# A change to a kernel

A Trainium2 kernel in Tile. Each change is traced through the code before it is run; then its result is given, and at the end why.

## The inputs

The reference program's inputs, by name, type and shape:

~~~text
x: float32 [2, 1024, 256]
cond_1024: float32 [2, 256]
L0_cond_Wx: float32 [256, 1024]
L0_cond_Wh: float32 [256, 1024]
L0_cond_b: float32 [1024]
L1_cond_W_router: float32 [8, 512]
L1_cond_router_bias: float32 [8]
L1_cond_s_w1: float32 [2, 512, 256]
L1_cond_s_w3: float32 [2, 512, 256]
L1_cond_s_w2: float32 [2, 256, 512]
L1_cond_r_w1: float32 [8, 256, 256]
L1_cond_r_w2: float32 [8, 256, 256]
~~~

## The kernel

This version passes the check below.

~~~python
from contextlib import ExitStack
import concourse.bass as bass
import concourse.tile as tile
from concourse import mybir
from concourse.masks import make_identity
from concourse._compat import with_exitstack
F32 = mybir.dt.float32
AF = mybir.ActivationFunctionType
ALU = mybir.AluOpType
AX = mybir.AxisListType
PSUM = bass.MemoryType.PSUM
P = 128
N = 2
T = 1024
D = 256
K = D // P
Q = 4
ROWS = P // Q
TB = ROWS // N
E = 8
HR = 256
NS = 2
HS = 512
TOP_K = 2
TOK = 512
SUB = TOK // P
NBLK = N * T // TOK
NTILE = N * T // P
@with_exitstack
def lstm_moe_kernel(
    ctx: ExitStack,
    tc: tile.TileContext,
    xT: bass.AP,
    condT: bass.AP,
    wx: bass.AP,
    wh: bass.AP,
    b: bass.AP,
    wrT: bass.AP,
    rbias: bass.AP,
    s_w1T: bass.AP,
    s_w3T: bass.AP,
    s_w2T: bass.AP,
    r_w1T: bass.AP,
    r_w2T: bass.AP,
    out: bass.AP,
):
    nc = tc.nc
    const = ctx.enter_context(tc.tile_pool(name="const", bufs=1))
    wx_sb = const.tile([P, K, 4 * D], F32, name="wx_sb")
    wh_sb = const.tile([P, K, 4 * D], F32, name="wh_sb")
    cond_sb = const.tile([P, K, N], F32, name="cond_sb")
    xT_sb = const.tile([P, K, T, N], F32, name="xT_sb")
    b_sb = const.tile([P, 4 * D], F32, name="b_sb")
    one_sb = const.tile([P, ROWS], F32, name="one_sb")
    nc.vector.memset(b_sb, 0.0)
    nc.vector.memset(one_sb, 0.0)
    nc.vector.memset(one_sb[0:1, :], 1.0)
    xT_v = xT.rearrange("(k p) t n -> p k t n", p=P)
    nc.sync.dma_start(out=b_sb[0:1, :], in_=b)
    nc.sync.dma_start(out=cond_sb, in_=condT.rearrange("(k p) n -> p k n", p=P))
    for k in range(K):
        nc.sync.dma_start(out=wx_sb[:, k, :], in_=wx[k * P : (k + 1) * P, :])
        nc.scalar.dma_start(out=wh_sb[:, k, :], in_=wh[k * P : (k + 1) * P, :])
    for q in range(4):
        for k in range(K):
            cols = slice(q * T // 4, (q + 1) * T // 4)
            nc.sync.dma_start(out=xT_sb[:, k, cols, :], in_=xT_v[:, k, cols, :])
    wr_sb = const.tile([P, 2 * K, E], F32, name="wr_sb")
    rb_sb = const.tile([P, E], F32, name="rb_sb")
    w1_sb = const.tile([P, K, NS * HS], F32, name="w1_sb")
    w3_sb = const.tile([P, K, NS * HS], F32, name="w3_sb")
    w2_sb = const.tile([P, NS * HS // P, D], F32, name="w2_sb")
    r1_sb = const.tile([P, K, E * HR], F32, name="r1_sb")
    r2_sb = const.tile([P, E * HR // P, D], F32, name="r2_sb")
    nc.sync.dma_start(out=wr_sb, in_=wrT.rearrange("(k p) e -> p k e", p=P))
    nc.sync.dma_start(out=rb_sb, in_=rbias.to_broadcast([P, E]))
    nc.sync.dma_start(out=w1_sb, in_=s_w1T.rearrange("(k p) f -> p k f", p=P))
    nc.sync.dma_start(out=w3_sb, in_=s_w3T.rearrange("(k p) f -> p k f", p=P))
    nc.sync.dma_start(out=w2_sb, in_=s_w2T.rearrange("(c p) d -> p c d", p=P))
    nc.sync.dma_start(out=r1_sb, in_=r_w1T.rearrange("(k p) f -> p k f", p=P))
    nc.sync.dma_start(out=r2_sb, in_=r_w2T.rearrange("(c p) d -> p c d", p=P))
    ident = const.tile([P, P], F32, name="ident")
    make_identity(nc, ident)
    x2T = const.tile([P, K, N, T], F32, name="x2T")
    with tc.tile_pool(name="gates_ps", bufs=2, space=PSUM) as gates_ps, tc.tile_pool(
        name="step", bufs=3
    ) as stepp:
        SLOT = K * ROWS
        DIAG = SLOT + N
        hs, diags = [], []
        for i in range(2):
            flat = const.tile([P, TB * DIAG], F32, name=f"h{i}")
            nc.gpsimd.memset(flat, 0.0)
            hs.append(
                flat[:, : TB * SLOT].rearrange("p (u k r) -> p u k r", k=K, r=ROWS)
            )
            diags.append(flat.rearrange("p (u s) -> p u s", s=DIAG))
        def h_at(t):
            return hs[t // TB % 2][:, t % TB]
        def h_cols(t):
            u = t % TB
            return h_at(t)[:, :, N * u : N * (u + 1)]
        def project(grp):
            ps = gates_ps.tile([P, 4, K, 32], F32, name="ps")
            for k in range(-1, K):
                for q in range(Q):
                    cols = slice(q * D, (q + 1) * D)
                    nc.tensor.matmul(
                        ps[q * ROWS : (q + 1) * ROWS],
                        one_sb if k < 0 else xT_sb[:, k, grp * TB : (grp + 1) * TB, :],
                        b_sb[:, cols] if k < 0 else wx_sb[:, k, cols],
                        start=(k < 0),
                        stop=False,
                        skip_group_check=True,
                    )
            return ps
        def residual(grp, u0, u1):
            t0 = grp * TB - 1
            for n in range(N):
                h_n = diags[grp % 2][:, u0:u1, n : n + ROWS + 1 : ROWS]
                nc.gpsimd.tensor_add(
                    x2T[:, :, n, t0 + u0 : t0 + u1],
                    xT_sb[:, :, t0 + u0 : t0 + u1, n],
                    h_n.rearrange("p u k -> p k u"),
                )
        nc.vector.tensor_copy(h_cols(0), cond_sb)
        c_prev = stepp.tile([P, K, N], F32, name="c_new")
        nc.vector.memset(c_prev, 0.0)
        nxt = project(0)
        for t in range(T):
            grp, u = divmod(t, TB)
            if u == 0:
                ps = nxt
            for k in range(K):
                for q in range(Q):
                    nc.tensor.matmul(
                        ps[q * ROWS : (q + 1) * ROWS],
                        h_at(t)[:, k, :],
                        wh_sb[:, k, q * D : (q + 1) * D],
                        start=False,
                        stop=(u == TB - 1 and k == K - 1),
                        skip_group_check=True,
                    )
            if u == 0 and t + TB < T:
                nxt = project(grp + 1)
            gT = stepp.tile([P, 4, K, ROWS], F32, name="gT")
            nc.vector.transpose(
                gT.rearrange("p a k r -> p (a k r)"), ps.rearrange("p a k j -> p (a k j)")
            )
            rows = slice(N * u, N * (u + 1))
            sig = stepp.tile([P, 3, K, N], F32, name="sig")
            g = stepp.tile([P, K, N], F32, name="g")
            nc.scalar.activation(sig, gT[:, 0:3, :, rows], AF.Sigmoid)
            nc.scalar.activation(g, gT[:, 3, :, rows], AF.Tanh)
            fc = stepp.tile([P, K, N], F32, name="fc")
            nc.vector.tensor_mul(fc, sig[:, 1], c_prev)
            ig = stepp.tile([P, K, N], F32, name="ig")
            nc.vector.tensor_mul(ig, sig[:, 0], g)
            c_new = stepp.tile([P, K, N], F32, name="c_new")
            nc.vector.tensor_add(c_new, fc, ig)
            tanh_c = stepp.tile([P, K, N], F32, name="tanh_c")
            nc.scalar.activation(tanh_c, c_new, AF.Tanh)
            nc.vector.tensor_mul(h_cols(t + 1), sig[:, 2], tanh_c)
            c_prev = c_new
            if u == TB - 1:
                residual(grp, 1 if grp == 0 else 0, TB)
        residual(T // TB, 0, 1)
    x2 = x2T.rearrange("p k n t -> p k (n t)")
    out_v = out.rearrange("n t d -> (n t) d")
    gate = const.tile([P, NTILE, E], F32, name="gate")
    with tc.tile_pool(name="route", bufs=1) as route, tc.tile_pool(
        name="route_ps", bufs=1, space=PSUM
    ) as route_ps:
        cond_b = route.tile([P, K, N, P], F32, name="cond_b")
        nc.vector.tensor_copy(
            cond_b, cond_sb.unsqueeze(3).to_broadcast([P, K, N, P])
        )
        lg = route_ps.tile([P, NTILE, E], F32, name="lg")
        for i in range(NTILE):
            n = i * P // T
            for k in range(2 * K):
                lhs = x2[:, k, i * P : (i + 1) * P] if k < K else cond_b[:, k - K, n, :]
                nc.tensor.matmul(
                    lg[:, i, :], lhs, wr_sb[:, k, :], start=(k == 0), stop=(k == 2 * K - 1)
                )
        def big(name):
            return route.tile([P, NTILE, E], F32, name=name)
        def small(name):
            return route.tile([P, NTILE], F32, name=name)
        def wide(a):
            return a.unsqueeze(2).to_broadcast([P, NTILE, E])
        rev = route.tile([P, E], F32, name="rev")
        nc.gpsimd.iota(
            rev,
            pattern=[[-1, E]],
            base=E,
            channel_multiplier=0,
            allow_small_or_imprecise_dtypes=True,
        )
        rev_w = rev.unsqueeze(1).to_broadcast([P, NTILE, E])
        s = big("s")
        nc.scalar.activation(s, lg, AF.Sigmoid)
        sel = big("sel")
        nc.vector.tensor_tensor(
            sel, s, rb_sb.unsqueeze(1).to_broadcast([P, NTILE, E]), ALU.add
        )
        hots = []
        for j in range(TOP_K):
            m = small(f"m{j}")
            nc.vector.tensor_reduce(m, sel, AX.X, ALU.max)
            eq = big(f"eq{j}")
            nc.vector.tensor_tensor(eq, sel, wide(m), ALU.is_equal)
            pos = big(f"pos{j}")
            nc.vector.tensor_tensor(pos, eq, rev_w, ALU.mult)
            first = small(f"first{j}")
            nc.vector.tensor_reduce(first, pos, AX.X, ALU.max)
            hot = big(f"hot{j}")
            nc.vector.tensor_tensor(hot, pos, wide(first), ALU.is_equal)
            hots.append(hot)
            if j + 1 < TOP_K:
                left = big(f"left{j}")
                nc.vector.scalar_tensor_tensor(left, hot, -3.0e38, sel, ALU.mult, ALU.add)
                sel = left
        hot = big("hot")
        nc.vector.tensor_add(hot, hots[0], hots[1])
        picked = big("picked")
        nc.vector.tensor_mul(picked, hot, s)
        den = small("den")
        nc.vector.tensor_reduce(den, picked, AX.X, ALU.add)
        ok = small("ok")
        nc.vector.tensor_scalar(ok, den, 1e-9, None, ALU.is_gt)
        den_e = small("den_e")
        nc.vector.tensor_scalar(den_e, den, 1e-9, None, ALU.add)
        rec = small("rec")
        nc.vector.reciprocal(rec, den_e)
        rec_ok = small("rec_ok")
        nc.vector.tensor_mul(rec_ok, rec, ok)
        even = small("even")
        nc.vector.tensor_scalar(even, ok, -1.0 / TOP_K, 1.0 / TOP_K, ALU.mult, ALU.add)
        scaled = big("scaled")
        nc.vector.tensor_tensor(scaled, picked, wide(rec_ok), ALU.mult)
        evened = big("evened")
        nc.vector.tensor_tensor(evened, hot, wide(even), ALU.mult)
        nc.vector.tensor_add(gate, scaled, evened)
    with tc.tile_pool(name="hidden", bufs=2) as hidden, tc.tile_pool(
        name="work", bufs=3
    ) as work, tc.tile_pool(name="up_ps", bufs=4, space=PSUM) as up_ps, tc.tile_pool(
        name="down_ps", bufs=3, space=PSUM
    ) as down_ps:
        for blk in range(NBLK):
            toks = slice(blk * TOK, (blk + 1) * TOK)
            h_s = hidden.tile([P, NS * HS // P, TOK], F32, name="h_s")
            for c in range(NS * HS // P):
                cols = slice(c * P, (c + 1) * P)
                up = up_ps.tile([P, TOK], F32, name="up")
                for k in range(K):
                    nc.tensor.matmul(
                        up, w1_sb[:, k, cols], x2[:, k, toks], start=(k == 0), stop=(k == K - 1)
                    )
                val = up_ps.tile([P, TOK], F32, name="up")
                for k in range(K):
                    nc.tensor.matmul(
                        val, w3_sb[:, k, cols], x2[:, k, toks], start=(k == 0), stop=(k == K - 1)
                    )
                act = work.tile([P, TOK], F32, name="act")
                nc.scalar.activation(act, up, AF.Silu)
                nc.vector.tensor_mul(h_s[:, c, :], act, val)
            h_r = hidden.tile([P, E * HR // P, TOK], F32, name="h_r", bufs=1)
            for c in range(E * HR // P):
                cols = slice(c * P, (c + 1) * P)
                up = up_ps.tile([P, TOK], F32, name="up")
                for k in range(K):
                    nc.tensor.matmul(
                        up, r1_sb[:, k, cols], x2[:, k, toks], start=(k == 0), stop=(k == K - 1)
                    )
                nc.scalar.activation(h_r[:, c, :], up, AF.Gelu)
            for j in range(SUB):
                i = blk * SUB + j
                cols = slice(j * P, (j + 1) * P)
                acc = work.tile([P, D], F32, name="acc")
                ps_s = down_ps.tile([P, D], F32, name="down")
                for c in range(NS * HS // P):
                    nc.tensor.matmul(
                        ps_s, h_s[:, c, cols], w2_sb[:, c, :], start=(c == 0), stop=(c == NS * HS // P - 1)
                    )
                nc.vector.tensor_scalar(acc, ps_s, 1.0 / NS, None, ALU.mult)
                for e in range(E):
                    ps_r = down_ps.tile([P, D], F32, name="down")
                    for h in range(HR // P):
                        c = e * (HR // P) + h
                        nc.tensor.matmul(
                            ps_r, h_r[:, c, cols], r2_sb[:, c, :], start=(h == 0), stop=(h == HR // P - 1)
                        )
                    nc.vector.scalar_tensor_tensor(
                        acc, ps_r, gate[:, i, e : e + 1], acc, ALU.mult, ALU.add
                    )
                ps_x = down_ps.tile([P, D], F32, name="down")
                x_kqj = ps_x.rearrange("p (q k j) -> p k q j", q=Q, k=K)
                for k in range(K):
                    nc.tensor.transpose(
                        x_kqj[:, k], x2[:, k, i * P : (i + 1) * P], ident
                    )
                res = work.tile([P, D], F32, name="res")
                nc.vector.scalar_tensor_tensor(
                    res, acc, 1.0 / (NS + TOP_K), ps_x, ALU.mult, ALU.add
                )
                nc.sync.dma_start(out=out_v[i * P : (i + 1) * P, :], in_=res)
def kernel(
    x,
    cond_1024,
    L0_cond_Wx,
    L0_cond_Wh,
    L0_cond_b,
    L1_cond_W_router,
    L1_cond_router_bias,
    L1_cond_s_w1,
    L1_cond_s_w3,
    L1_cond_s_w2,
    L1_cond_r_w1,
    L1_cond_r_w2,
):
    import numpy as np
    import concourse.bacc as bacc
    from concourse.bass_utils import run_bass_kernel_spmd
    def units(w):
        w = np.asarray(w)
        return w.reshape(Q, K, ROWS, -1).swapaxes(0, 1).reshape(w.shape)
    def gates(w):
        w = np.asarray(w)
        return w.reshape(-1, 4, Q, D // Q).swapaxes(1, 2).reshape(w.shape)
    def up(w):
        return units(np.asarray(w).transpose(2, 0, 1).reshape(D, -1))
    def down(w):
        return np.asarray(w).transpose(0, 2, 1).reshape(-1, D)
    wr = np.asarray(L1_cond_W_router).T
    ins = {
        "xT": units(np.asarray(x).transpose(2, 1, 0)),
        "condT": units(np.asarray(cond_1024).T),
        "wx": gates(units(L0_cond_Wx)),
        "wh": gates(units(L0_cond_Wh)),
        "b": gates(np.asarray(L0_cond_b).reshape(1, -1)),
        "wrT": np.concatenate([units(wr[:D]), units(wr[D:])]),
        "rbias": np.asarray(L1_cond_router_bias).reshape(1, -1),
        "s_w1T": up(L1_cond_s_w1),
        "s_w3T": up(L1_cond_s_w3),
        "s_w2T": down(L1_cond_s_w2),
        "r_w1T": up(L1_cond_r_w1),
        "r_w2T": down(L1_cond_r_w2),
    }
    nc = bacc.Bacc("TRN2", target_bir_lowering=False, num_devices=1)
    arrays, args = {}, []
    for name, a in ins.items():
        a = np.ascontiguousarray(a)
        arrays[f"in_{name}_dram"] = a
        args.append(
            nc.dram_tensor(
                f"in_{name}_dram", a.shape, mybir.dt.from_np(a.dtype), kind="ExternalInput"
            ).ap()
        )
    args.append(nc.dram_tensor("out_dram", (N, T, D), F32, kind="ExternalOutput").ap())
    with tile.TileContext(nc) as tc:
        with tc.manual_schedule():
            lstm_moe_kernel(tc, *args)
    r = run_bass_kernel_spmd(nc, [arrays], core_ids=[0])
    return r.results[0]["out_dram"]
~~~

## The check

Each version is built for the chip and then run in the instruction-level simulator with its race detector on. The run must end, and the outputs must be finite and agree with the reference within bounds. A version can fail by a data race, a semaphore race, a deadlock, NaN or inf, wrong values, a read of memory that it has not written, or a refusal by the build. The simulator fills memory that was never written with NaN and refuses most reads of bytes that still belong to an earlier tile. Tile gives a tile its slot at its first write; tiles of one tag take their slots in the order in which the code first writes them, while other ready work may be reordered; a deadlock over slots is found when the kernel is built. The race detector takes semaphore waits and drains, with what follows from them, as order. Queue order serves between TensorE's matmuls and transposes, except in the row-tile case below; on another engine it does not order a compute instruction's write after an earlier compute instruction's read, whatever the distance. It also counts as data races, when nothing orders them, two engines on one PSUM bank and 32-partition quadrant, reads included; two matmuls from different row tiles of one tiling mode into one bank and quadrant; and two Pool instructions in which different Q7 cores both read or both write the same 16 partitions, the cores being counted from each operand's start partition. A wait on an engine's compute instruction covers its earlier compute instructions. Most reads of SBUF or PSUM bytes last written under another tensor's name are refused, padding included.

## Change 1, to the kernel above

~~~diff
--- before.py
+++ after.py
@@ -1,3 +1,4 @@
+from collections import deque
 from contextlib import ExitStack
 import concourse.bass as bass
 import concourse.tile as tile
@@ -5,6 +6,7 @@
 from concourse.masks import make_identity
 from concourse._compat import with_exitstack
 F32 = mybir.dt.float32
+BF16 = mybir.dt.bfloat16
 AF = mybir.ActivationFunctionType
 ALU = mybir.AluOpType
 AX = mybir.AxisListType
@@ -22,10 +24,28 @@
 NS = 2
 HS = 512
 TOP_K = 2
-TOK = 512
-SUB = TOK // P
-NBLK = N * T // TOK
-NTILE = N * T // P
+GROUPS = [128] * 7 + [64] * 2
+KEEP_BUSY = 0
+OUT_SCALE = 1.0 / (NS + TOP_K)
+RSQRT2 = 0.7071067811865476
+class Fill:
+    def __init__(self):
+        self.pe, self.act, self.dve = deque(), deque(), deque()
+        self.step = 0
+    def add(self, queue, cost, fn, lag):
+        queue.append((self.step + lag, cost, fn))
+    def to_act(self, cost, fn, lag=0):
+        self.add(self.act, cost, fn, lag)
+    def to_dve(self, cost, fn, lag=1):
+        self.add(self.dve, cost, fn, lag)
+    def run(self, queue, budget):
+        while queue and queue[0][0] <= self.step and queue[0][1] <= budget:
+            _, cost, fn = queue.popleft()
+            budget -= cost
+            fn()
+    def run_pe(self, count):
+        for _ in range(min(count, len(self.pe))):
+            self.pe.popleft()()
 @with_exitstack
 def lstm_moe_kernel(
     ctx: ExitStack,
@@ -79,232 +99,331 @@
     nc.sync.dma_start(out=w2_sb, in_=s_w2T.rearrange("(c p) d -> p c d", p=P))
     nc.sync.dma_start(out=r1_sb, in_=r_w1T.rearrange("(k p) f -> p k f", p=P))
     nc.sync.dma_start(out=r2_sb, in_=r_w2T.rearrange("(c p) d -> p c d", p=P))
+    SHARED = OUT_SCALE / NS
     ident = const.tile([P, P], F32, name="ident")
     make_identity(nc, ident)
-    x2T = const.tile([P, K, N, T], F32, name="x2T")
-    with tc.tile_pool(name="gates_ps", bufs=2, space=PSUM) as gates_ps, tc.tile_pool(
-        name="step", bufs=3
-    ) as stepp:
-        SLOT = K * ROWS
-        DIAG = SLOT + N
-        hs, diags = [], []
-        for i in range(2):
-            flat = const.tile([P, TB * DIAG], F32, name=f"h{i}")
-            nc.gpsimd.memset(flat, 0.0)
-            hs.append(
-                flat[:, : TB * SLOT].rearrange("p (u k r) -> p u k r", k=K, r=ROWS)
-            )
-            diags.append(flat.rearrange("p (u s) -> p u s", s=DIAG))
-        def h_at(t):
-            return hs[t // TB % 2][:, t % TB]
-        def h_cols(t):
-            u = t % TB
-            return h_at(t)[:, :, N * u : N * (u + 1)]
-        def project(grp):
-            ps = gates_ps.tile([P, 4, K, 32], F32, name="ps")
-            for k in range(-1, K):
-                for q in range(Q):
-                    cols = slice(q * D, (q + 1) * D)
-                    nc.tensor.matmul(
-                        ps[q * ROWS : (q + 1) * ROWS],
-                        one_sb if k < 0 else xT_sb[:, k, grp * TB : (grp + 1) * TB, :],
-                        b_sb[:, cols] if k < 0 else wx_sb[:, k, cols],
-                        start=(k < 0),
-                        stop=False,
-                        skip_group_check=True,
-                    )
-            return ps
-        def residual(grp, u0, u1):
-            t0 = grp * TB - 1
-            for n in range(N):
-                h_n = diags[grp % 2][:, u0:u1, n : n + ROWS + 1 : ROWS]
-                nc.gpsimd.tensor_add(
-                    x2T[:, :, n, t0 + u0 : t0 + u1],
-                    xT_sb[:, :, t0 + u0 : t0 + u1, n],
-                    h_n.rearrange("p u k -> p k u"),
+    ident_s = const.tile([P, P], F32, name="ident_s")
+    nc.vector.tensor_scalar(ident_s, ident, 1.0 / SHARED, None, ALU.mult)
+    rev = const.tile([P, E], F32, name="rev")
+    nc.gpsimd.iota(
+        rev,
+        pattern=[[-1, E]],
+        base=E,
+        channel_multiplier=0,
+        allow_small_or_imprecise_dtypes=True,
+    )
+    x2T = const.tile([P, K, T, N], F32, name="x2T")
+    gates_ps = ctx.enter_context(tc.tile_pool(name="gates_ps", bufs=2, space=PSUM))
+    fill_ps = ctx.enter_context(tc.tile_pool(name="fill_ps", bufs=4, space=PSUM))
+    lg_ps = ctx.enter_context(tc.tile_pool(name="lg_ps", bufs=1, space=PSUM))
+    stepp = ctx.enter_context(tc.tile_pool(name="step", bufs=3))
+    hidden = ctx.enter_context(tc.tile_pool(name="hidden", bufs=1))
+    work = ctx.enter_context(tc.tile_pool(name="work", bufs=3))
+    route = ctx.enter_context(tc.tile_pool(name="route", bufs=2))
+    fill = Fill()
+    if KEEP_BUSY:
+        busy_ps = ctx.enter_context(tc.tile_pool(name="busy_ps", bufs=1, space=PSUM))
+        busy_w = const.tile([P, P], BF16, name="busy_w")
+        busy_x = const.tile([P, 512], BF16, name="busy_x")
+        nc.vector.memset(busy_w, 1.0)
+        nc.vector.memset(busy_x, 1.0)
+        busy = busy_ps.tile([P, 512], F32, name="busy")
+    cond_lg = const.tile([P, E], F32, name="cond_lg")
+    x2 = x2T.rearrange("p k t n -> p k (t n)")
+    out_tn = out.rearrange("n t d -> t n d")
+    def condition_scores():
+        cond_b = const.tile([P, K, P // N, N], F32, name="cond_b")
+        nc.vector.tensor_copy(
+            cond_b, cond_sb.unsqueeze(2).to_broadcast([P, K, P // N, N])
+        )
+        lg = lg_ps.tile([P, 2, E], F32, name="lg")
+        for k in range(K):
+            nc.tensor.matmul(
+                lg[:, 0, :], cond_b[:, k].rearrange("p s n -> p (s n)"), wr_sb[:, K + k, :],
+                start=(k == 0), stop=(k == K - 1),
+            )
+        nc.vector.tensor_copy(cond_lg, lg[:, 0, :])
+    def experts(t0, S):
+        W = N * S
+        NT = W // P
+        mov = [x2[:, k, N * t0 : N * t0 + W] for k in range(K)]
+        st = {}
+        def lhs(k, i):
+            return toks(mov[k], i)
+        def toks(a, i):
+            return a[:, i * P : (i + 1) * P]
+        def scores(i):
+            if i == 0:
+                st["lg"] = lg_ps.tile([P, 2, E], F32, name="lg")
+            for k in range(K):
+                nc.tensor.matmul(
+                    st["lg"][:, i, :], lhs(k, i), wr_sb[:, k, :],
+                    start=(k == 0), stop=(k == K - 1),
                 )
-        nc.vector.tensor_copy(h_cols(0), cond_sb)
-        c_prev = stepp.tile([P, K, N], F32, name="c_new")
-        nc.vector.memset(c_prev, 0.0)
-        nxt = project(0)
-        for t in range(T):
-            grp, u = divmod(t, TB)
-            if u == 0:
-                ps = nxt
-            for k in range(K):
-                for q in range(Q):
-                    nc.tensor.matmul(
-                        ps[q * ROWS : (q + 1) * ROWS],
-                        h_at(t)[:, k, :],
-                        wh_sb[:, k, q * D : (q + 1) * D],
-                        start=False,
-                        stop=(u == TB - 1 and k == K - 1),
-                        skip_group_check=True,
-                    )
-            if u == 0 and t + TB < T:
-                nxt = project(grp + 1)
-            gT = stepp.tile([P, 4, K, ROWS], F32, name="gT")
-            nc.vector.transpose(
-                gT.rearrange("p a k r -> p (a k r)"), ps.rearrange("p a k j -> p (a k j)")
-            )
-            rows = slice(N * u, N * (u + 1))
-            sig = stepp.tile([P, 3, K, N], F32, name="sig")
-            g = stepp.tile([P, K, N], F32, name="g")
-            nc.scalar.activation(sig, gT[:, 0:3, :, rows], AF.Sigmoid)
-            nc.scalar.activation(g, gT[:, 3, :, rows], AF.Tanh)
-            fc = stepp.tile([P, K, N], F32, name="fc")
-            nc.vector.tensor_mul(fc, sig[:, 1], c_prev)
-            ig = stepp.tile([P, K, N], F32, name="ig")
-            nc.vector.tensor_mul(ig, sig[:, 0], g)
-            c_new = stepp.tile([P, K, N], F32, name="c_new")
-            nc.vector.tensor_add(c_new, fc, ig)
-            tanh_c = stepp.tile([P, K, N], F32, name="tanh_c")
-            nc.scalar.activation(tanh_c, c_new, AF.Tanh)
-            nc.vector.tensor_mul(h_cols(t + 1), sig[:, 2], tanh_c)
-            c_prev = c_new
-            if u == TB - 1:
-                residual(grp, 1 if grp == 0 else 0, TB)
-        residual(T // TB, 0, 1)
-    x2 = x2T.rearrange("p k n t -> p k (n t)")
-    out_v = out.rearrange("n t d -> (n t) d")
-    gate = const.tile([P, NTILE, E], F32, name="gate")
-    with tc.tile_pool(name="route", bufs=1) as route, tc.tile_pool(
-        name="route_ps", bufs=1, space=PSUM
-    ) as route_ps:
-        cond_b = route.tile([P, K, N, P], F32, name="cond_b")
-        nc.vector.tensor_copy(
-            cond_b, cond_sb.unsqueeze(3).to_broadcast([P, K, N, P])
-        )
-        lg = route_ps.tile([P, NTILE, E], F32, name="lg")
-        for i in range(NTILE):
-            n = i * P // T
-            for k in range(2 * K):
-                lhs = x2[:, k, i * P : (i + 1) * P] if k < K else cond_b[:, k - K, n, :]
-                nc.tensor.matmul(
-                    lg[:, i, :], lhs, wr_sb[:, k, :], start=(k == 0), stop=(k == 2 * K - 1)
-                )
+            if i == NT - 1:
+                fill.to_dve(0.2, add_condition)
         def big(name):
-            return route.tile([P, NTILE, E], F32, name=name)
+            return route.tile([P, NT, E], F32, name=name)
         def small(name):
-            return route.tile([P, NTILE], F32, name=name)
+            return route.tile([P, NT], F32, name=name)
         def wide(a):
-            return a.unsqueeze(2).to_broadcast([P, NTILE, E])
-        rev = route.tile([P, E], F32, name="rev")
-        nc.gpsimd.iota(
-            rev,
-            pattern=[[-1, E]],
-            base=E,
-            channel_multiplier=0,
-            allow_small_or_imprecise_dtypes=True,
-        )
-        rev_w = rev.unsqueeze(1).to_broadcast([P, NTILE, E])
-        s = big("s")
-        nc.scalar.activation(s, lg, AF.Sigmoid)
-        sel = big("sel")
-        nc.vector.tensor_tensor(
-            sel, s, rb_sb.unsqueeze(1).to_broadcast([P, NTILE, E]), ALU.add
-        )
-        hots = []
-        for j in range(TOP_K):
-            m = small(f"m{j}")
-            nc.vector.tensor_reduce(m, sel, AX.X, ALU.max)
-            eq = big(f"eq{j}")
-            nc.vector.tensor_tensor(eq, sel, wide(m), ALU.is_equal)
-            pos = big(f"pos{j}")
-            nc.vector.tensor_tensor(pos, eq, rev_w, ALU.mult)
-            first = small(f"first{j}")
-            nc.vector.tensor_reduce(first, pos, AX.X, ALU.max)
-            hot = big(f"hot{j}")
-            nc.vector.tensor_tensor(hot, pos, wide(first), ALU.is_equal)
-            hots.append(hot)
-            if j + 1 < TOP_K:
-                left = big(f"left{j}")
-                nc.vector.scalar_tensor_tensor(left, hot, -3.0e38, sel, ALU.mult, ALU.add)
-                sel = left
-        hot = big("hot")
-        nc.vector.tensor_add(hot, hots[0], hots[1])
-        picked = big("picked")
-        nc.vector.tensor_mul(picked, hot, s)
-        den = small("den")
-        nc.vector.tensor_reduce(den, picked, AX.X, ALU.add)
-        ok = small("ok")
-        nc.vector.tensor_scalar(ok, den, 1e-9, None, ALU.is_gt)
-        den_e = small("den_e")
-        nc.vector.tensor_scalar(den_e, den, 1e-9, None, ALU.add)
-        rec = small("rec")
-        nc.vector.reciprocal(rec, den_e)
-        rec_ok = small("rec_ok")
-        nc.vector.tensor_mul(rec_ok, rec, ok)
-        even = small("even")
-        nc.vector.tensor_scalar(even, ok, -1.0 / TOP_K, 1.0 / TOP_K, ALU.mult, ALU.add)
-        scaled = big("scaled")
-        nc.vector.tensor_tensor(scaled, picked, wide(rec_ok), ALU.mult)
-        evened = big("evened")
-        nc.vector.tensor_tensor(evened, hot, wide(even), ALU.mult)
-        nc.vector.tensor_add(gate, scaled, evened)
-    with tc.tile_pool(name="hidden", bufs=2) as hidden, tc.tile_pool(
-        name="work", bufs=3
-    ) as work, tc.tile_pool(name="up_ps", bufs=4, space=PSUM) as up_ps, tc.tile_pool(
-        name="down_ps", bufs=3, space=PSUM
-    ) as down_ps:
-        for blk in range(NBLK):
-            toks = slice(blk * TOK, (blk + 1) * TOK)
-            h_s = hidden.tile([P, NS * HS // P, TOK], F32, name="h_s")
-            for c in range(NS * HS // P):
-                cols = slice(c * P, (c + 1) * P)
-                up = up_ps.tile([P, TOK], F32, name="up")
+            return a.unsqueeze(2).to_broadcast([P, NT, E])
+        def add_condition():
+            st["z"] = big("z")
+            nc.vector.tensor_add(
+                st["z"], st["lg"][:, :NT, :], cond_lg.unsqueeze(1).to_broadcast([P, NT, E])
+            )
+            fill.to_act(0.25, squash, lag=1)
+        def squash():
+            st["s"] = big("s")
+            nc.scalar.activation(st["s"], st["z"], AF.Sigmoid)
+            for fn in choose():
+                fill.to_dve(0.18, fn)
+        def choose():
+            s = st["s"]
+            rev_w = rev.unsqueeze(1).to_broadcast([P, NT, E])
+            ops = []
+            sel0 = big("sel")
+            ops.append(lambda: nc.vector.tensor_tensor(
+                sel0, s, rb_sb.unsqueeze(1).to_broadcast([P, NT, E]), ALU.add))
+            sel = sel0
+            hots = []
+            for j in range(TOP_K):
+                m, eq, pos = small(f"m{j}"), big(f"eq{j}"), big(f"pos{j}")
+                first, hot = small(f"first{j}"), big(f"hot{j}")
+                ops.append(lambda m=m, sel=sel: nc.vector.tensor_reduce(m, sel, AX.X, ALU.max))
+                ops.append(lambda eq=eq, sel=sel, m=m: nc.vector.tensor_tensor(
+                    eq, sel, wide(m), ALU.is_equal))
+                ops.append(lambda pos=pos, eq=eq: nc.vector.tensor_tensor(pos, eq, rev_w, ALU.mult))
+                ops.append(lambda first=first, pos=pos: nc.vector.tensor_reduce(
+                    first, pos, AX.X, ALU.max))
+                ops.append(lambda hot=hot, pos=pos, first=first: nc.vector.tensor_tensor(
+                    hot, pos, wide(first), ALU.is_equal))
+                hots.append(hot)
+                if j + 1 < TOP_K:
+                    left = big(f"left{j}")
+                    ops.append(lambda left=left, hot=hot, sel=sel: nc.vector.scalar_tensor_tensor(
+                        left, hot, -3.0e38, sel, ALU.mult, ALU.add))
+                    sel = left
+            hot, picked = big("hot"), big("picked")
+            den, ok, den_e, rec = small("den"), small("ok"), small("den_e"), small("rec")
+            rec_ok, even = small("rec_ok"), small("even")
+            scaled, evened, gate = big("scaled"), big("evened"), big("gate")
+            st["gate"] = gate
+            g = OUT_SCALE / 2
+            ops += [
+                lambda: nc.vector.tensor_add(hot, hots[0], hots[1]),
+                lambda: nc.vector.tensor_mul(picked, hot, s),
+                lambda: nc.vector.tensor_reduce(den, picked, AX.X, ALU.add),
+                lambda: nc.vector.tensor_scalar(ok, den, 1e-9, None, ALU.is_gt),
+                lambda: nc.vector.tensor_scalar(den_e, den, 1e-9, None, ALU.add),
+                lambda: nc.vector.reciprocal(rec, den_e),
+                lambda: nc.vector.scalar_tensor_tensor(rec_ok, rec, g, ok, ALU.mult, ALU.mult),
+                lambda: nc.vector.tensor_scalar(
+                    even, ok, -g / TOP_K, g / TOP_K, ALU.mult, ALU.add),
+                lambda: nc.vector.tensor_tensor(scaled, picked, wide(rec_ok), ALU.mult),
+                lambda: nc.vector.tensor_tensor(evened, hot, wide(even), ALU.mult),
+                lambda: nc.vector.tensor_add(gate, scaled, evened),
+            ]
+            return ops
+        def up_product(ps, half, w, c, k):
+            nc.tensor.matmul(
+                ps[:, half, :W], w[:, k, c * P : (c + 1) * P], mov[k],
+                start=(k == 0), stop=(k == K - 1), skip_group_check=True,
+            )
+        def shared_up(c, i):
+            if i == 0:
+                if c == 0:
+                    st["h_s"] = hidden.tile([P, NS * HS // P, N * P], F32, name="h_s")
+                st["up"] = fill_ps.tile([P, 2, 256], F32, name="ps_f")
+            up_product(st["up"], i // K, w3_sb if i // K else w1_sb, c, i % K)
+            if i == 2 * K - 1:
+                ps = st["up"]
+                fill.to_act(0.4, lambda: shared_act(c, ps))
+        def shared_act(c, ps):
+            sg = work.tile([P, N * P], F32, name="sg")
+            nc.scalar.activation(sg[:, :W], ps[:, 0, :W], AF.Sigmoid)
+            y = work.tile([P, N * P], F32, name="y")
+            fill.to_dve(0.4, lambda: nc.vector.tensor_mul(y[:, :W], ps[:, 0, :W], sg[:, :W]))
+            fill.to_dve(0.4, lambda: nc.vector.tensor_mul(
+                st["h_s"][:, c, :W], ps[:, 1, :W], y[:, :W]))
+        def routed_up(c2, i):
+            if i == 0:
+                if c2 == 0:
+                    st["h_r"] = hidden.tile([P, E * HR // P, N * P], F32, name="h_r")
+                st["up"] = fill_ps.tile([P, 2, 256], F32, name="ps_f")
+            up_product(st["up"], i // K, r1_sb, 2 * c2 + i // K, i % K)
+            if i == 2 * K - 1:
+                ps = st["up"]
+                fill.to_act(0.65, lambda: routed_act(c2, ps))
+        def routed_act(c2, ps):
+            er = work.tile([P, 2, N * P], F32, name="er")
+            nc.scalar.activation(er[:, :, :W], ps[:, :, :W], AF.Erf, scale=RSQRT2)
+            fill.to_dve(0.7, lambda: nc.vector.scalar_tensor_tensor(
+                st["h_r"][:, 2 * c2 : 2 * c2 + 2, :W], er[:, :, :W], 1.0, ps[:, :, :W],
+                ALU.add, ALU.mult))
+        def shared_down(i, c):
+            if c < 0:
+                st["down"] = fill_ps.tile([P, 2, 256], F32, name="ps_f")
+                x_kqj = st["down"][:, 0, :].rearrange("p (q k j) -> p k q j", q=Q, k=K)
                 for k in range(K):
                     nc.tensor.matmul(
-                        up, w1_sb[:, k, cols], x2[:, k, toks], start=(k == 0), stop=(k == K - 1)
+                        x_kqj[:, k], lhs(k, i), ident_s,
+                        start=(k == 0), stop=False, skip_group_check=True,
                     )
-                val = up_ps.tile([P, TOK], F32, name="up")
-                for k in range(K):
-                    nc.tensor.matmul(
-                        val, w3_sb[:, k, cols], x2[:, k, toks], start=(k == 0), stop=(k == K - 1)
-                    )
-                act = work.tile([P, TOK], F32, name="act")
-                nc.scalar.activation(act, up, AF.Silu)
-                nc.vector.tensor_mul(h_s[:, c, :], act, val)
-            h_r = hidden.tile([P, E * HR // P, TOK], F32, name="h_r", bufs=1)
-            for c in range(E * HR // P):
-                cols = slice(c * P, (c + 1) * P)
-                up = up_ps.tile([P, TOK], F32, name="up")
-                for k in range(K):
-                    nc.tensor.matmul(
-                        up, r1_sb[:, k, cols], x2[:, k, toks], start=(k == 0), stop=(k == K - 1)
-                    )
-                nc.scalar.activation(h_r[:, c, :], up, AF.Gelu)
-            for j in range(SUB):
-                i = blk * SUB + j
-                cols = slice(j * P, (j + 1) * P)
-                acc = work.tile([P, D], F32, name="acc")
-                ps_s = down_ps.tile([P, D], F32, name="down")
-                for c in range(NS * HS // P):
-                    nc.tensor.matmul(
-                        ps_s, h_s[:, c, cols], w2_sb[:, c, :], start=(c == 0), stop=(c == NS * HS // P - 1)
-                    )
-                nc.vector.tensor_scalar(acc, ps_s, 1.0 / NS, None, ALU.mult)
-                for e in range(E):
-                    ps_r = down_ps.tile([P, D], F32, name="down")
-                    for h in range(HR // P):
-                        c = e * (HR // P) + h
-                        nc.tensor.matmul(
-                            ps_r, h_r[:, c, cols], r2_sb[:, c, :], start=(h == 0), stop=(h == HR // P - 1)
-                        )
-                    nc.vector.scalar_tensor_tensor(
-                        acc, ps_r, gate[:, i, e : e + 1], acc, ALU.mult, ALU.add
-                    )
-                ps_x = down_ps.tile([P, D], F32, name="down")
-                x_kqj = ps_x.rearrange("p (q k j) -> p k q j", q=Q, k=K)
-                for k in range(K):
-                    nc.tensor.transpose(
-                        x_kqj[:, k], x2[:, k, i * P : (i + 1) * P], ident
-                    )
-                res = work.tile([P, D], F32, name="res")
-                nc.vector.scalar_tensor_tensor(
-                    res, acc, 1.0 / (NS + TOP_K), ps_x, ALU.mult, ALU.add
+                return
+            last = c == NS * HS // P - 1
+            nc.tensor.matmul(
+                st["down"][:, 0, :], toks(st["h_s"][:, c, :], i), w2_sb[:, c, :],
+                start=False, stop=last, skip_group_check=True,
+            )
+            if last:
+                ps = st["down"]
+                fill.to_dve(0.45, lambda: begin_sum(i, ps))
+        def begin_sum(i, ps):
+            st["acc", i] = work.tile([P, D], F32, name="acc")
+            nc.vector.tensor_scalar(st["acc", i], ps[:, 0, :], SHARED, None, ALU.mult)
+        def routed_down(i, e2, j):
+            if j == 0:
+                st["down"] = fill_ps.tile([P, 2, 256], F32, name="ps_f")
+            ps, half, h = st["down"], j // (HR // P), j % (HR // P)
+            c = (2 * e2 + half) * (HR // P) + h
+            nc.tensor.matmul(
+                ps[:, half, :], toks(st["h_r"][:, c, :], i), r2_sb[:, c, :],
+                start=(h == 0), stop=(h == HR // P - 1), skip_group_check=True,
+            )
+            if j == 2 * (HR // P) - 1:
+                for half in range(2):
+                    fill.to_dve(0.5, lambda half=half: add_expert(i, 2 * e2 + half, ps[:, half, :]))
+        def add_expert(i, e, ps):
+            acc = st["acc", i]
+            nc.vector.scalar_tensor_tensor(
+                acc, ps, st["gate"][:, i, e : e + 1], acc, ALU.mult, ALU.add
+            )
+            if e == E - 1:
+                t = t0 + i * (P // N)
+                nc.sync.dma_start(out=out_tn[t : t + P // N], in_=acc)
+        units = [lambda i=i: scores(i) for i in range(NT)]
+        for c in range(NS * HS // P):
+            units += [lambda c=c, i=i: shared_up(c, i) for i in range(2 * K)]
+        for c2 in range(E * HR // P // 2):
+            units += [lambda c2=c2, i=i: routed_up(c2, i) for i in range(2 * K)]
+        for i in range(NT):
+            units += [lambda i=i, c=c: shared_down(i, c) for c in range(-1, NS * HS // P)]
+            for e2 in range(E // 2):
+                units += [
+                    lambda i=i, e2=e2, j=j: routed_down(i, e2, j)
+                    for j in range(2 * (HR // P))
+                ]
+        fill.pe.extend(units)
+    SLOT = K * ROWS
+    DIAG = SLOT + N
+    hs, diags = [], []
+    for i in range(2):
+        flat = const.tile([P, TB * DIAG], F32, name=f"h{i}")
+        nc.gpsimd.memset(flat, 0.0)
+        hs.append(flat[:, : TB * SLOT].rearrange("p (u k r) -> p u k r", k=K, r=ROWS))
+        diags.append(flat.rearrange("p (u s) -> p u s", s=DIAG)[:, :, :SLOT])
+    def h_at(t):
+        return hs[t // TB % 2][:, t % TB]
+    def h_cols(t):
+        u = t % TB
+        return h_at(t)[:, :, N * u : N * (u + 1)]
+    def project(ps, grp, k):
+        for q in range(Q):
+            cols = slice(q * D, (q + 1) * D)
+            nc.tensor.matmul(
+                ps[q * ROWS : (q + 1) * ROWS],
+                one_sb if k < 0 else xT_sb[:, k, grp * TB : (grp + 1) * TB, :],
+                b_sb[:, cols] if k < 0 else wx_sb[:, k, cols],
+                start=(k < 0),
+                stop=False,
+                skip_group_check=True,
+            )
+    def gates_tile():
+        return gates_ps.tile([P, 4, K, 32], F32, name="ps")
+    def residual(grp, u0, u1):
+        t0 = grp * TB - 1
+        nc.gpsimd.tensor_add(
+            x2T[:, :, t0 + u0 : t0 + u1, :],
+            xT_sb[:, :, t0 + u0 : t0 + u1, :],
+            diags[grp % 2][:, u0:u1].rearrange("p u (k r) -> p k u r", r=ROWS)[:, :, :, :N],
+        )
+    ends, e0 = {}, 0
+    for S in GROUPS:
+        ends[e0 + S - 1] = (e0, S)
+        e0 += S
+    assert e0 == T
+    nc.vector.tensor_copy(h_cols(0), cond_sb)
+    c_prev = stepp.tile([P, K, N], F32, name="c_new")
+    nc.vector.memset(c_prev, 0.0)
+    nxt = gates_tile()
+    for k in range(-1, K):
+        project(nxt, 0, k)
+    condition_scores()
+    due = 0
+    for t in range(T):
+        fill.step = t
+        grp, u = divmod(t, TB)
+        if u == 0:
+            ps = nxt
+        for k in range(K):
+            for q in range(Q):
+                nc.tensor.matmul(
+                    ps[q * ROWS : (q + 1) * ROWS],
+                    h_at(t)[:, k, :],
+                    wh_sb[:, k, q * D : (q + 1) * D],
+                    start=False,
+                    stop=(u == TB - 1 and k == K - 1),
+                    skip_group_check=True,
                 )
-                nc.sync.dma_start(out=out_v[i * P : (i + 1) * P, :], in_=res)
+        if t + TB < T:
+            if u == 1:
+                nxt = gates_tile()
+            if u in (1, 6, 11):
+                project(nxt, grp + 1, u // 5 - 1)
+        for _ in range(KEEP_BUSY):
+            nc.tensor.matmul(busy, busy_w, busy_x, start=True, stop=True, skip_group_check=True)
+        left = max(1, due - t)
+        fill.run_pe(-(-len(fill.pe) // left))
+        gT = stepp.tile([P, 4, K, ROWS], F32, name="gT")
+        nc.vector.transpose(
+            gT.rearrange("p a k r -> p (a k r)"), ps.rearrange("p a k j -> p (a k j)")
+        )
+        rows = slice(N * u, N * (u + 1))
+        sig = stepp.tile([P, 3, K, N], F32, name="sig")
+        g = stepp.tile([P, K, N], F32, name="g")
+        nc.scalar.activation(sig, gT[:, 0:3, :, rows], AF.Sigmoid)
+        nc.scalar.activation(g, gT[:, 3, :, rows], AF.Tanh)
+        fc = stepp.tile([P, K, N], F32, name="fc")
+        nc.vector.tensor_mul(fc, sig[:, 1], c_prev)
+        ig = stepp.tile([P, K, N], F32, name="ig")
+        nc.vector.tensor_mul(ig, sig[:, 0], g)
+        c_new = stepp.tile([P, K, N], F32, name="c_new")
+        nc.vector.tensor_add(c_new, fc, ig)
+        tanh_c = stepp.tile([P, K, N], F32, name="tanh_c")
+        nc.scalar.activation(tanh_c, c_new, AF.Tanh)
+        fill.run(fill.act, 1.4)
+        nc.vector.tensor_mul(h_cols(t + 1), sig[:, 2], tanh_c)
+        c_prev = c_new
+        if u == TB - 1:
+            residual(grp, 1 if grp == 0 else 0, TB)
+            if t == T - 1:
+                residual(T // TB, 0, 1)
+        if t - 1 in ends or t == T - 1:
+            if t == T - 1:
+                drain(fill)
+            t0, S = ends[t if t == T - 1 else t - 1]
+            experts(t0, S)
+            due = t + S
+        fill.run(fill.dve, 0.9)
+    drain(fill)
+def drain(fill):
+    while fill.pe or fill.act or fill.dve:
+        fill.step += 1
+        fill.run_pe(4)
+        fill.run(fill.act, 100.0)
+        fill.run(fill.dve, 100.0)
 def kernel(
     x,
     cond_1024,
~~~

### Trace

1. Hunks in order.
- Imports and constants: `deque`, `BF16`, `GROUPS = [128] * 7 + [64] * 2`, `KEEP_BUSY = 0`, and class `Fill` with three queues, per-step budgets and lags.
- Setup: `ident_s` and `rev` in `const`. `x2T` becomes [P, K, T, N]. PSUM pools are `gates_ps` (2), `fill_ps` (4) and `lg_ps` (1). SBUF pools are `step`, `hidden` (1), `work` (3) and `route` (2).
- `condition_scores` computes `cond_lg` once. `experts(t0, S)` queues scores, up, down and DVE/ACT closures for N*S tokens.
- The scan: `project` is split over u = 1, 6, 11. `residual` becomes one Pool add. `experts` is called inside the time loop. `drain` empties the queues.

2. PSUM and SBUF space. The PSUM tiles each fit one 2 KiB bank, and 2 + 4 + 1 = 7 of 8 banks. The large SBUF terms are about 121 KB const, 24.6 KB hidden, 15.4 KB work, and a few KB for step and route, near 170 KB against about 208 KiB. Space closes.

3. Indices of the new `residual`. `h_cols` writes flat offset 64u + 32k + 2u + n = 66u + 32k + n. The read `diags[...][:, u0:u1]`, split `(k r)` and cut to `:N`, gives 66u + 32k + n. For u = 15 the slice ends at 990 + 64 = 1054, inside 1056. The operands are SBUF on Pool with three free dimensions. `x2T` and `xT_sb` share the [K, T, N] layout. The addresses agree.

4. `project` timing. TB = 16, so there are 64 groups. For u = 1, 6, 11 the expression `u // 5 - 1` gives -1, 0, 1, which is the bias with start, then both x halves. The first recurrence matmul into `nxt` comes at the next u = 0, after all three. The previous tile in that slot had its last transpose at the prior u = 15, before u = 1. This closes.

5. Accumulation flags in the shared `fill_ps` bank. In `up_product`, half 0 runs k = 0, 1 to its end, then half 1 starts with `start=True`. The Trainium skill's PSUM page says first_mm clears the bank's bits but not its data, and half 0 adds nothing afterwards. In `shared_down(i, -1)`, k = 0 starts and k = 1 has `start=False` on disjoint columns, whose bits that start cleared, so it overwrites. The w2 products then add to set bits. The scale also works: `ident_s` is 1/SHARED and `begin_sum` multiplies by SHARED.

6. Formulas. Silu becomes sigmoid(up) * up * val. Gelu becomes (erf(x/sqrt 2) + 1) * x, and the missing half is in `g = OUT_SCALE / 2`. `rec_ok` and `even` both carry g. Values close.

7. When are the tokens read, compared with when `x2T` is written? `ends` has key 127 → (0, 128). The call `if t - 1 in ends` fires at t = 128 and fills `fill.pe` with 2 + 32 + 32 + 50 = 116 units; `due = 256`. At t = 129, left = 127 and ceil(116/127) = 1, so `scores(0)` is issued. At t = 130, `scores(1)` is issued.

8. `scores(0)` reads `mov[k]` columns 0..127, times 0..63. `scores(1)` reads columns 128..255, times 64..127. The writers up to t = 130 are the calls under `if u == TB - 1:`. Group 0 at t = 15 has u0 = 1 and t0 = -1, writing times 0..14. Group 1 at t = 31 has t0 = 15 and writes 15..30. Group 7 at t = 127 has t0 = 7 * 16 - 1 = 111 and writes 111..126.

9. Who writes time 127? Its state is `h_cols(128)`, slot 0 of group 8. It exists after t = 127, but its residual is `residual(8, 0, TB)`, issued at t = 143 and covering 127..142. The only other single-slot call, `residual(T // TB, 0, 1)`, sits under `if t == T - 1` and covers time 1023. Nothing initialises `x2T`, since no memset names it. So at t = 130 the stationary operand of `scores(1)` includes columns 254 and 255 of `x2`, which nothing has written.

10. Could Tile hold `scores(1)` back until the t = 143 add? Dependencies are taken from the access history as instructions are traced. The matmul is traced first, so the later add becomes a write after read and waits for the matmul. The reorder freedom cannot put that write ahead of the earlier read. The finding stands: bytes never written are read, which the simulator holds as NaN. `shared_up(0, 0)` at t = 131 reads the same two columns as moving data.

11. Other groups. The group ending at 255 queues at t = 256 and has the same gap at time 255, filled at t = 271. The same happens at every end except the last, where `residual(T // TB, 0, 1)` precedes `experts`.

12. Slot pressure at the end, as a second suspicion. At t = 960, 52 old units plus 90 new ones remain, with rate 3 from t = 961, then 2 from t = 977. DVE takes one 0.5 add per step, and the F3 pair finishes at t = 982. The 23 routing ops at 0.18 run five per step over t = 984..988, delaying the second shared tile's reads to t = 989. The sixth shared tile's first matmul is also issued in step 989 and needs that slot. The DVE reads depend only on the step-989 recurrence matmuls, ahead of that matmul on PE, so the engines form no cycle. How the builder treats this under `manual_schedule` is not shown.

13. `hidden` with one buffer: the previous group's `h_r` reads end at t = 978, before the next group's writes to it. In `drain`, one tile finishes per pass and is read one pass later, within four slots.

14. Weighing. The unwritten read at time 127 is certain on every schedule and is reached at step 130, long before the tight slots near t = 989. The forecast is a failure by a read of memory never written.

Verdict before the run: it reads memory that it has not written, or goes out of bounds (chance of passing: 4 in 100).

### Result

The version read memory that it had not written, or went out of bounds.

~~~text
RuntimeError: Attempt to read data for sbuf tensor x2T_106 (id: 22) accessed memory that's partially uninitialized
~~~

## Trying a fix

Steps 8 to 11 found this fault. The message's `x2T_106`, partially uninitialized, is their `x2T` with time 127 unwritten, read by `scores(1)`; id 22 and suffix 106 are only labels. A repair must trace each boundary time's residual before `experts` queues its readers.

~~~diff
--- before.py
+++ after.py
@@ -408,7 +408,6 @@
         c_prev = c_new
         if u == TB - 1:
-            residual(grp, 1 if grp == 0 else 0, TB)
-            if t == T - 1:
-                residual(T // TB, 0, 1)
+            residual(grp, 1, TB)
+            residual(grp + 1, 0, 1)
         if t - 1 in ends or t == T - 1:
             if t == T - 1:
~~~

At t = 127 the two adds write times 112 to 126 and then 127, whose state `h_cols(128)` was written just before. All 64 groups together cover 0 to 1023 once, so both readers and later ends close. One extra Pool add per group needs no space. The simulator now passes step 130, so later risks open: bank races, and the values. The build already passed with the tight `ps_f` slots near step 989, so a pass is likelier. Chance of passing: 82 in 100.

The patched version passed the check.

The run confirms that no unwritten column of `x2T` is read now; it was not run on a chip. The patch cures the fault, keeps the overlap, and gives up only the single add per group: 63 more Pool adds. By the code, single adds at the ends alone should also serve.

"Must trace each boundary time's residual before `experts` queues" overstates: tracing it before the first matmul reading it suffices. "One extra Pool add per group" excludes group 63, which had one. The message names no reader; `scores(1)` is inferred.

## Why change 1 failed

The deciding rule is in the check: no read before a write. The dependency order comes from the code's trace order, so a write traced later cannot serve an earlier read.

In the passing kernel, all residuals, `residual(T // TB, 0, 1)` included, preceded every read of `x2`. A chip would be harmed too (not run): the matmuls would use whatever SBUF held, giving wrong scores and expert outputs for the last time of each of the first seven groups.

The trace in hindsight. The forecast before the first run was right, and steps 7 to 9 decided it.

Step 11 is false in "The same happens at every end except the last". For the end at 959, 52 old units delay `scores(0)` to t = 979, while `residual(60, 0, TB)` writes time 959 at t = 975. The gap bites at 127, 255 and so on to 895.

Step 13 is false in "one tile finishes per pass": a `shared_down` tile takes 9 units at 4 per pass, so a pass in the middle of it finishes none.

Step 12 left the builder's treatment open. The check builds a version before it runs it and finds a deadlock over slots at the build, so a run that got as far as a refused read implies that the builder accepted this schedule. The patched version passed as well.

To carry over. When consumers move from after a loop into it, compute the last index each producer call has written at the step where the consumer is issued, especially where the producer lags by one step and runs only at block ends.
